# A change to a kernel

A Trainium2 kernel in Tile. Each change is traced through the code before it is run; then its result is given, and at the end why.

## The inputs

From the reference program:

~~~python
kernel_name = 'mk_macaron_d1_jaxref_r4_9d5a06'
~~~

The reference program's inputs, by name, type and shape:

~~~text
L0_attn_x: float32 [4, 1024, 256]
L0_attn_lnq_s: float32 [256]
L0_attn_lnq_b: float32 [256]
L0_attn_Wq: float32 [256, 1024]
L0_attn_bq: float32 [1024]
L0_attn_lnk_s: float32 [256]
L0_attn_lnk_b: float32 [256]
L0_attn_Wk: float32 [256, 1024]
L0_attn_bk: float32 [1024]
L0_attn_lnv_s: float32 [256]
L0_attn_lnv_b: float32 [256]
L0_attn_Wv: float32 [256, 1024]
L0_attn_bv: float32 [1024]
L0_attn_Wo: float32 [1024, 256]
L0_attn_bo: float32 [256]
L0_attn_lnm_s: float32 [256]
L0_attn_lnm_b: float32 [256]
L0_attn_W1: float32 [256, 512]
L0_attn_b1: float32 [512]
L0_attn_W2: float32 [512, 256]
L0_attn_b2: float32 [256]
L0_ffn_gate_W: float32 [256, 8]
L0_ffn_W1: float32 [8, 256, 128]
L0_ffn_b1: float32 [8, 128]
L0_ffn_W2: float32 [8, 128, 256]
L0_ffn_b2: float32 [8, 256]
L0_ffn_Ws1: float32 [256, 128]
L0_ffn_bs1: float32 [128]
L0_ffn_Ws2: float32 [128, 256]
L0_ffn_bs2: float32 [256]
L0_ffn_route_scale: float32 []
~~~

## The kernel

This version passes the check below. Parts that the changes do not touch are left out, as marked.

~~~python
import math
from itertools import chain
import concourse.bass as bass
import concourse.tile as tile
from concourse import mybir, bass_isa
from concourse.masks import make_identity
F32 = mybir.dt.float32
F16 = mybir.dt.float16
BF16 = mybir.dt.bfloat16
I32 = mybir.dt.int32
AF = mybir.ActivationFunctionType
ALU = mybir.AluOpType
AX = mybir.AxisListType
PSUM = bass.MemoryType.PSUM
P = 128
D = 256
S = 1024
NT = S // P
H = 16
HD = 64
NPAIR = H // 2
E = 8
HID = 128
MH = 512
EPS = 1e-5
CX = 4.0
CQK = 8.0
AQK = CX * CQK
CV = 8.0
AV = CX * CV
CWO = 32.0
CW1 = 32.0
CG = 16.0
CW2 = 32.0
# ... lines 35 to 42 stand in the diff
BPT = 2
BPK = 3
LT = 1
LV = 4
class Kernel:
    def __init__(self, tc, a, nb):
        self.tc, self.nc, self.a, self.nb = tc, tc.nc, a, nb
        self.n = 0
        self.fill = []
        self.owed = 0.0
    def tile(self, pool, shape, dt, tag, **kw):
        self.n += 1
# ... lines 55 to 60 stand in the diff
        tc = self.tc
# ... lines 62 to 75 stand in the diff
                first = chain(self.front(0, x0), self.front_ln(0))
                rest = self.setup_attention()
                while True:
                    a = next(first, None)
                    b = next(rest, None)
                    if a is None and b is None:
                        break
            with tc.tile_pool(name="att", bufs=1) as self.ap:
                self.attention()
                self.drain()
    def push(self, rank, g):
        at = len(self.fill)
        while at and self.fill[at - 1][0] > rank:
            at -= 1
        self.fill.insert(at, (rank, g))
        return g
    def pump(self, budget):
        self.owed += budget
        while self.owed > 0 and self.fill:
            item = self.fill[0]
            c = next(item[1], None)
            if c is None:
                self.fill.remove(item)
            else:
                self.owed -= c
        self.owed = min(self.owed, 1.0)
    def drain(self, g=None):
        while self.fill and (g is None or any(x[1] is g for x in self.fill)):
            self.owed = 0.0
            self.pump(0.1)
    def finish(self, g):
        self.fill = [x for x in self.fill if x[1] is not g]
        for _ in g:
            pass
    def split_w(self, src, scale, col, name, width):
        nc = self.nc
        C = src.shape[1]
        if name is None:
            hi = self.tile(self.sp, [P, C, width], F16, "sph", bufs=2)
            lo = self.tile(self.sp, [P, C, width], F16, "spl", bufs=2)
        else:
            hi = self.cp.tile([P, C, width], F16, tag=name + "h", name=name + "h")
            lo = self.cp.tile([P, C, width], F16, tag=name + "l", name=name + "l")
        def go():
            for c in range(C):
                if col is not None:
                    nc.vector.tensor_scalar(src[:, c, :], src[:, c, :], col[:, c:c + 1], scale, ALU.mult, ALU.mult)
                    nc.scalar.copy(hi[:, c, :], src[:, c, :])
                    nc.vector.tensor_tensor(lo[:, c, :], src[:, c, :], hi[:, c, :], ALU.subtract)
                else:
                    nc.scalar.mul(hi[:, c, :], src[:, c, :], scale)
                    nc.vector.scalar_tensor_tensor(lo[:, c, :], src[:, c, :], scale, hi[:, c, :],
                                                   ALU.mult, ALU.subtract)
                yield 0
        return hi, lo, go()
    def split_to(self, src, scale, col, dram, at):
        C, width = src.shape[1:]
        hi, lo, g = self.split_w(src, scale, col, None, width)
# ... lines 134 to 143 stand in the diff
            pass
        return hi, lo
    def cols(self, ap, n, name):
        t = self.cp.tile([P, n], F32, tag=name, name=name)
        self.nc.sync.dma_start(t[:], ap.rearrange("(c p) -> p c", p=P), allow_slow_non_contiguous=True)
        return t
    def load_w(self, ap, c, width):
        t = self.tile(self.sp, [P, c, width], F32, "wload")
        self.nc.sync.dma_start(t[:], ap.rearrange("(c p) n -> p c n", p=P))
        return t
    def bias_cols(self, w, bcol, scale, base, name):
        nc = self.nc
        n = base.shape[1]
        out = self.cp.tile([P, n], F32, tag=name, name=name)
        ps = self.F_()
        for i in range(n):
            for kc in range(2):
                nc.tensor.matmul(ps[:, i:i + 1], w[:, kc, i * P:(i + 1) * P], bcol[:, kc:kc + 1],
                                 start=(kc == 0), stop=(kc == 1))
        nc.vector.tensor_tensor(out[:], ps[:, :n], base[:], ALU.add)
        nc.vector.tensor_scalar(out[:], out[:], scale, None, ALU.mult)
        return out
    def row_bcast(self, ap, n, name):
        t = self.cp.tile([P, n], F32, tag=name, name=name)
        self.nc.sync.dma_start(t[:], ap.rearrange("(o n) -> o n", o=1).broadcast_to([P, n]))
        return t
    def setup_ffn(self):
        nc, a, cp = self.nc, self.a, self.cp
        self.ident = cp.tile([P, P], F32, tag="ident", name="ident")
        make_identity(nc, self.ident[:])
        gw = self.tile(self.sp, [P, 2, E], F32, "gwl", bufs=1)
        nc.sync.dma_start(gw[:], a["gW"].rearrange("(c p) n -> p c n", p=P))
        self.rs = self.row_bcast(a["rs"], 1, "rs")
        wf = self.tile(self.sp, [P, E + 1, 512], F32, "wf", bufs=1)
        for kc in range(2):
            nc.sync.dma_start(wf[:, :E, kc * HID:(kc + 1) * HID],
                              a["W1f"][:, kc * P:(kc + 1) * P, :].rearrange("e p h -> p e h"))
            nc.sync.dma_start(wf[:, E, kc * HID:(kc + 1) * HID], a["Ws1"][kc * P:(kc + 1) * P, :])
        self.b1 = cp.tile([P, E + 1], F32, tag="b1f", name="b1f")
        nc.sync.dma_start(self.b1[:, :E], a["b1f"].rearrange("e p -> p e"), allow_slow_non_contiguous=True)
        nc.sync.dma_start(self.b1[:, E:], a["bs1"].rearrange("(p o) -> p o", o=1), allow_slow_non_contiguous=True)
        nc.sync.dma_start(wf[:, :E, 2 * HID:], a["W2f"].rearrange("e p n -> p e n"))
        nc.sync.dma_start(wf[:, E, 2 * HID:], a["Ws2"])
        b2 = self.tile(self.sp, [E + 1, 1, D], F32, "b2f", bufs=1)
# ... lines 188 to 199 stand in the diff
        nc.vector.scalar_tensor_tensor(self.b2l[:], b2[:, 0, :], CW2, self.b2h[:], ALU.mult, ALU.subtract)
        self.rank = cp.tile([P, NT, E], F32, tag="rank", name="rank")
        nc.gpsimd.iota(self.rank[:], [[0, NT], [-1, E]], base=E, channel_multiplier=0,
                       allow_small_or_imprecise_dtypes=True)
        self.gth = cp.tile([E + 1, S], F16, tag="gth", name="gth")
        self.gtl = cp.tile([E + 1, S], F16, tag="gtl", name="gtl")
        nc.gpsimd.memset(self.gth[:], CG)
        nc.gpsimd.memset(self.gtl[:], 0.0)
    def setup_attention(self):
        nc, a, cp = self.nc, self.a, self.cp
        self.mk = cp.tile([1, 2, P], F16, tag="mk", name="mk")
        nc.gpsimd.memset(self.mk[:], 0.0)
        nc.gpsimd.memset(self.mk[:, 0, P - 1:P], -999.0)
        nc.gpsimd.memset(self.mk[:, 1, 0:1], 1.0 / SEXP)
        self.V = []
        for i in range(2):
            t = cp.tile([P, NT, 2, 129], F16, tag=f"V{i}", name=f"V{i}")
            nc.gpsimd.memset(t[:, :, :, 64:65], 1.0)
# ... lines 218 to 224 stand in the diff
            base = self.cols(a[f"b{n}"], NPAIR, f"b{n}base")
# ... lines 226 to 236 stand in the diff
        s = self.cols(a["lnm_s"], 2, "lnms")
        bc = self.cols(a["lnm_b"], 2, "lnmb")
# ... lines 239 to 247 stand in the diff
        u = self.tile(self.mp, [P, n], F32, "rsq_u", bufs=2)
        nc.vector.tensor_scalar(out.bitcast(I32), v.bitcast(I32), 1, None, ALU.logical_shift_right)
        nc.vector.tensor_scalar(out.bitcast(I32), out.bitcast(I32), -1, 0x5f3759df, ALU.mult, ALU.add)
        for _ in range(4):
            nc.vector.tensor_tensor(u[:], out, out, ALU.mult)
            nc.vector.scalar_tensor_tensor(u[:], u[:], -0.5, v, ALU.mult, ALU.mult)
            nc.vector.scalar_tensor_tensor(out, u[:], 1.5, out, ALU.add, ALU.mult)
    def stats(self, x, res):
        nc = self.nc
        mv = self.tile(self.mp, [P, NT, 2], F32, "mv", bufs=2)
        for t in range(NT):
            st = self.tile(self.mp, [P, 6], F32, "bst", bufs=2)
            nc.vector.bn_stats(st[:], x[:, t, :])
            nc.vector.bn_aggr(mv[:, t, :], st[:])
            if t % 2:
                yield 0.6
        v = self.tile(self.mp, [P, NT], F32, "var", bufs=2)
        nc.vector.tensor_scalar(v[:], mv[:, :, 1], EPS, None, ALU.add)
        r = self.tile(self.mp, [P, NT], F32, "rstd", bufs=2)
        self.rsqrt(r[:], v[:], NT)
        res.append((mv, r))
        yield 0.6
    def transposed(self, x, mv, r, hi, lo):
        nc = self.nc
        for g in range(4):
            xn = self.tile(self.mp, [P, 2, D], F32, "ld", bufs=3)
            for t in range(2):
                i = g * 2 + t
                nc.vector.tensor_scalar(xn[:, t, :], x[:, i, :], mv[:, i, 0:1], r[:, i:i + 1],
                                        ALU.subtract, ALU.mult)
            ps = self.F_()
            pv = ps[:].rearrange("p (k c) -> p k c", k=2)
            for kc in range(2):
                for t in range(2):
                    nc.tensor.transpose(pv[:, kc, t * P:(t + 1) * P], xn[:, t, kc * P:(kc + 1) * P], self.ident[:])
            o = slice(g * 256, g * 256 + 256)
            nc.scalar.copy(hi[:, :, o], pv)
            nc.vector.tensor_tensor(lo[:, :, o], pv, hi[:, :, o], ALU.subtract)
            yield 0.8
    def mm3(self, out, wh, wl, xh, xl, first=True, last=True):
        mm = self.nc.tensor.matmul
        mm(out, wh, xh, start=first, stop=False)
        mm(out, wh, xl, start=False, stop=False)
        mm(out, wl, xh, start=False, stop=last)
    def router(self, xh, xl, slot):
        nc, wk = self.nc, self.mp
        gh, gl = self.gw
        ps = self.F_()
        for t in range(NT):
            o = ps[:, t * E:(t + 1) * E]
            ts = slice(t * P, (t + 1) * P)
            for kc in range(2):
                self.mm3(o, xh[:, kc, ts], xl[:, kc, ts], gh[:, kc, :], gl[:, kc, :],
                         first=(kc == 0), last=(kc == 1))
        sc = self.tile(wk, [P, NT, E], F32, "sc")
        nc.scalar.activation(sc[:], ps[:, :NT * E].rearrange("p (t e) -> p t e", e=E), AF.Exp,
                             scale=-1.0 / (CX * CW1))
        nc.vector.tensor_scalar(sc[:], sc[:], 1.0, None, ALU.add)
        nc.vector.reciprocal(sc[:], sc[:])
        nc.vector.tensor_scalar(sc[:], sc[:], self.rs[:], None, ALU.mult)
        yield 1.6
        tops, ones = [], []
        cur = sc
        for i in range(2):
            m = self.tile(wk, [P, NT], F32, f"top{i}")
            nc.vector.tensor_reduce(m[:], cur[:], AX.X, ALU.max)
            eq = self.tile(wk, [P, NT, E], F32, "eq")
            bc = m[:].unsqueeze(2).to_broadcast([P, NT, E])
            nc.vector.tensor_tensor(eq[:], cur[:], bc, ALU.is_equal)
            nc.vector.tensor_tensor(eq[:], eq[:], self.rank[:], ALU.mult)
            f = self.tile(wk, [P, NT], F32, "first")
            nc.vector.tensor_reduce(f[:], eq[:], AX.X, ALU.max)
            oh = self.tile(wk, [P, NT, E], F32, f"oh{i}")
            nc.vector.tensor_tensor(oh[:], self.rank[:], f[:].unsqueeze(2).to_broadcast([P, NT, E]), ALU.is_equal)
            tops.append(m)
            ones.append(oh)
            if i == 0:
                nxt = self.tile(wk, [P, NT, E], F32, "sc2")
                nc.vector.scalar_tensor_tensor(nxt[:], oh[:], -1e30, sc[:], ALU.mult, ALU.add)
                cur = nxt
            yield 0.6
        den = self.tile(wk, [P, NT], F32, "den")
        nc.vector.tensor_tensor(den[:], tops[0][:], tops[1][:], ALU.add)
        nc.vector.reciprocal(den[:], den[:])
        nc.vector.tensor_scalar(den[:], den[:], CG, None, ALU.mult)
        g = self.tile(wk, [P, NT, E], F32, "gates")
        for i in range(2):
            nc.vector.tensor_tensor(tops[i][:], tops[i][:], den[:], ALU.mult)
            w = tops[i][:].unsqueeze(2).to_broadcast([P, NT, E])
            nc.vector.tensor_tensor(ones[i][:], ones[i][:], w, ALU.mult)
        nc.vector.tensor_tensor(g[:], ones[0][:], ones[1][:], ALU.add)
        yield 0.6
        for g2 in range(2):
            gt = self.tile(wk, [E, 512], F32, "ld", bufs=3)
            ps = self.F_()
            for t in range(4):
                nc.tensor.transpose(ps[:E, t * P:(t + 1) * P], g[:, g2 * 4 + t, :], self.ident[:])
            o = slice(g2 * 512, g2 * 512 + 512)
            nc.scalar.copy(gt[:], ps[:E, :])
            nc.sync.dma_start(self.gd[slot, :, o], gt[:])
            nc.scalar.copy(self.gth[:E, o], gt[:])
            nc.vector.tensor_tensor(self.gtl[:E, o], gt[:], self.gth[:E, o], ALU.subtract)
            yield 0.8
    def ffn(self, x, slot, burst):
        nc, wk = self.nc, self.mp
        res = []
        yield from self.stats(x, res)
        mv, r = res[0]
        nc.vector.tensor_scalar(r[:], r[:], CX, None, ALU.mult)
        xf = self.tile(wk, [P, 2, 2, S], F16, "xF")
        xh, xl = xf[:, 0], xf[:, 1]
        yield from self.transposed(x, mv, r, xh, xl)
        yield from self.router(xh, xl, slot)
# ... lines 361 to 449 stand in the diff
        v = self.tile(mp, [P, NT], F32, "var", bufs=2)
        nc.vector.tensor_tensor(v[:], r1[:], r1[:], ALU.mult)
        nc.vector.tensor_tensor(v[:], v[:], mv[:, :, 1], ALU.mult)
        nc.vector.tensor_scalar(v[:], v[:], EPS, None, ALU.add)
        r2 = self.tile(mp, [P, NT], F32, "rstd2")
        self.rsqrt(r2[:], v[:], NT)
        nc.vector.scalar_tensor_tensor(r2[:], r2[:], CX, r1[:], ALU.mult, ALU.mult)
# ... lines 457 to 486 stand in the diff
                yield 1.3
            st += [hi, lo]
    def stack(self, b, p, j):
        dma = self.nc.sync.dma_start
        qh, ql, kh, kl = self.staged[b, p]
        r = slice(j * 64, j * 64 + 64)
        A = self.tile(self.ap, [P, S], F16, "A", bufs=2)
        C = self.tile(self.ap, [P, S], F16, "C", bufs=2)
        dma(A[0:64, :], qh[r, :])
        dma(A[64:128, :], ql[r, :])
        dma(C[0:64, :], kh[r, :])
        dma(C[64:128, :], kh[r, :])
        self.stacks[b, p, j] = A, C, qh[r, :], kl[r, :]
    def project_v(self, b, p):
# ... lines 501 to 515 stand in the diff
            nc.scalar.copy(vs[:, :, :, 0:64], src)
            nc.vector.tensor_tensor(vs[:, :, :, 65:129], src, vs[:, :, :, 0:64], ALU.subtract)
# ... lines 518 to 527 stand in the diff
                nc.tensor.transpose(ps[:, t * P:(t + 1) * P], att[:, g * 4 + t, :], self.ident[:])
            os = slice(g * 512, g * 512 + 512)
            nc.scalar.activation(hi[:, os], ps[:], AF.Identity, bias=bias, scale=1.0)
            nc.vector.scalar_tensor_tensor(lo[:, os], ps[:], bias, hi[:, os], ALU.add, ALU.subtract)
            yield 0.8
    def scores(self, i):
        nc, ap = self.nc, self.ap
        mm = nc.tensor.matmul
        b, p, j, t = self.chunks[i]
        A, C, qh, kl = self.stacks[b, p, j]
        qs = slice(t * P, (t + 1) * P)
        ps = self.S_()
        for h in range(2):
            mm(ps[:, h * 512:h * 512 + 512], A[:, qs], C[:, h * 512:h * 512 + 512], start=True, stop=False,
               skip_group_check=True)
        if t == 0:
            mm(ps[:, S - P:], self.mk[:, 1, :], self.mk[:, 0, :], start=False, stop=False, skip_group_check=True)
        for h in range(2):
            mm(ps[:, h * 512:h * 512 + 512], qh[:, qs], kl[:, h * 512:h * 512 + 512], start=False, stop=True,
# ... lines 547 to 553 stand in the diff
    def turned(self, i):
        nc = self.nc
        pt = self.live[i]
        pk = self.tile(self.ap, [P, 2, S], F16, "pk", bufs=BPK)
        if HACT[i % len(HACT)]:
            nc.scalar.copy(pk[:, 0], pt[:])
        else:
            nc.vector.tensor_copy(pk[:, 0], pt[:])
        s = PLO * P
        if PLO:
            nc.gpsimd.tensor_tensor(pk[:, 1, :s], pt[:, :s], pk[:, 0, :s], ALU.subtract)
        if PLO < NT:
            nc.vector.tensor_tensor(pk[:, 1, s:], pt[:, s:], pk[:, 0, s:], ALU.subtract)
        pT = self.tile(self.ap, [P, 2 * NT, P], F16, "pT", bufs=NPT)
        nc.sync.dma_start_transpose(pT[:], pk[:].rearrange("p i k -> p (i k)"))
        self.live[i] = pT
    def values(self, i):
        nc, ap = self.nc, self.ap
        mm = nc.tensor.matmul
        b, p, j, t = self.chunks[i]
        pT = self.live.pop(i)
        V = self.V[(b * NPAIR + p) % 2]
        o = self.av[:, t % 4, :]
        for k in range(NT):
            vhi = V[:, k, j, 0:65]
            mm(o[:, 0:65], pT[:, k, :], vhi, start=(k == 0), stop=False, skip_group_check=True)
            mm(o[:, 0:64], pT[:, k, :], V[:, k, j, 65:129], start=False, stop=False, skip_group_check=True)
            mm(o[:, 0:65], pT[:, NT + k, :], vhi, start=False, stop=(k == NT - 1), skip_group_check=True)
        if t == 0 and j == 0:
            self.att[b, p] = self.tile(ap, [P, NT, P], F32, "at")
        if t % 2:
            w = self.av[:, t % 4 - 1:t % 4 + 1, :]
            rc = self.tile(ap, [P, 2], F32, "rc", bufs=2)
            nc.vector.reciprocal(rc[:], w[:, :, 64])
# ... lines 588 to 666 stand in the diff
        nc.vector.tensor_scalar(r[:], r[:], CX, None, ALU.mult)
        xf = self.tile(mp, [P, 2, 2, S], F16, "xF")
        xh, xl = xf[:, 0], xf[:, 1]
        yield from self.transposed(h, mv, r, xh, xl)
        for g in range(4):
            y = self.tile(mp, [P, 2, D], F32, "ld", bufs=3)
            nc.sync.dma_start(y[:], self.x1d[b][g * 256:g * 256 + 256, :].rearrange("(t p) d -> p t d", p=P))
# ... lines 674 to 715 stand in the diff
        yield 0
_MAP = {"x": "L0_attn_x", "gW": "L0_ffn_gate_W", "W1f": "L0_ffn_W1", "b1f": "L0_ffn_b1", "W2f": "L0_ffn_W2",
        "b2f": "L0_ffn_b2", "Ws1": "L0_ffn_Ws1", "bs1": "L0_ffn_bs1", "Ws2": "L0_ffn_Ws2", "bs2": "L0_ffn_bs2",
        "rs": "L0_ffn_route_scale"}
for _n in ("lnq_s", "lnq_b", "Wq", "bq", "lnk_s", "lnk_b", "Wk", "bk", "lnv_s", "lnv_b", "Wv", "bv", "Wo", "bo",
           "lnm_s", "lnm_b", "W1", "b1", "W2", "b2"):
    _MAP[_n] = "L0_attn_" + _n
def kernel(**inputs):
    import numpy as _np
    import concourse.bacc as _bacc
    from concourse.bass_utils import run_bass_kernel_spmd as _run
# ... lines 727 to 740 left out
~~~

## The check

Each version is built for the chip and then run in the instruction-level simulator with its race detector on. The run must end, and the outputs must be finite and agree with the reference within bounds. A version can fail by a data race, a semaphore race, a deadlock, NaN or inf, wrong values, a read of memory that it has not written, or a refusal by the build. The simulator fills memory that was never written with NaN and refuses most reads of bytes that still belong to an earlier tile. Tile gives a tile its slot at its first write; tiles of one tag take their slots in the order in which the code first writes them, while other ready work may be reordered; a deadlock over slots is found when the kernel is built.

## Change 1, to the kernel above

~~~diff
--- before.py
+++ after.py
@@ -35,8 +35,9 @@
 SEXP = 1.0 / (16.0 * AQK * AQK)
 CM = 1024.0
 LOGP = math.log(1024.0)
-FILL = 0.8
-NS = 2
+FILL = (1.2, 1.6, 1.4, 1.4)
+GP = 0
+BWO = 1
 PLO = 8
 HACT = (0,)
 NPT = 3
@@ -55,6 +56,8 @@
         return pool.tile(shape, dt, tag=tag, name=f"{tag}_{self.n}", **kw)
     def S_(self):
         return self.tile(self.psS, [P, 1024], F32, "S")
+    def C_(self):
+        return self.tile(self.psC, [P, 512], F32, "C")
     def F_(self):
         return self.tile(self.psF, [P, 512], F32, "F")
     def run(self):
@@ -62,14 +65,13 @@
         with tc.tile_pool(name="const", bufs=1) as self.cp, \
              tc.tile_pool(name="main", bufs=1) as self.mp, \
              tc.tile_pool(name="dram", bufs=1, space=bass.MemoryType.DRAM) as self.dp, \
-             tc.tile_pool(name="psS", bufs=NS, space=PSUM) as self.psS, \
+             tc.tile_pool(name="psS", bufs=2, space=PSUM) as self.psS, \
              tc.tile_pool(name="psA", bufs=1, space=PSUM) as self.psA, \
-             tc.tile_pool(name="psF", bufs=7 - 2 * NS, space=PSUM) as self.psF:
+             tc.tile_pool(name="psF", bufs=2, space=PSUM) as self.psF, \
+             tc.tile_pool(name="psC", bufs=1, space=PSUM) as self.psC:
             self.x1d = [self.tile(self.dp, [S, D], F32, f"x1d{b}") for b in range(self.nb)]
-            self.yd = [self.tile(self.dp, [S, D], F32, f"yd{b}") for b in range(self.nb)]
             self.gd = self.tile(self.dp, [2 * self.nb, E, S], F32, "gd")
-            self.wd = self.tile(self.dp, [E + 1, P, 2, 512], F16, "wd")
-            self.xa, self.x1, self.h = {}, {}, {}
+            self.xa, self.h = {}, {}
             with tc.tile_pool(name="setup", bufs=3) as self.sp:
                 x0 = self.load_x(0)
                 self.setup_ffn()
@@ -134,10 +136,6 @@
         yield from g
         for i, t in enumerate((hi, lo)):
             self.nc.sync.dma_start(dram[i, :, at:at + C * width].rearrange("p (c n) -> p c n", c=C), t[:])
-    def load_back(self, dram):
-        t = self.tile(self.mp, [P, 2, 8 * D], F16, "wb")
-        self.nc.sync.dma_start(t[:], dram[:].rearrange("i p n -> p i n"))
-        return t
     def split_now(self, *args):
         hi, lo, g = self.split_w(*args)
         for _ in g:
@@ -188,12 +186,11 @@
         nc.sync.dma_start(b2[:E, 0, :], a["b2f"])
         nc.sync.dma_start(b2[E:E + 1, 0, :], a["bs2"].rearrange("(o n) -> o n", o=1))
         self.gw = self.split_now(gw, CW1, None, "gw", E)
-        self.wfs = self.tile(self.sp, [P, E + 1, 2, 512], F16, "wfs", bufs=1)
+        self.wfs = cp.tile([P, E + 1, 2, 512], F16, tag="wfs", name="wfs")
         for e in range(E + 1):
             nc.scalar.mul(self.wfs[:, e, 0, :], wf[:, e, :], CW1)
             nc.vector.scalar_tensor_tensor(self.wfs[:, e, 1, :], wf[:, e, :], CW1, self.wfs[:, e, 0, :],
                                            ALU.mult, ALU.subtract)
-            nc.sync.dma_start(self.wd[e], self.wfs[:, e])
         self.b2h = cp.tile([E + 1, D], F16, tag="b2h", name="b2h")
         self.b2l = cp.tile([E + 1, D], F16, tag="b2l", name="b2l")
         nc.scalar.mul(self.b2h[:], b2[:, 0, :], CW2)
@@ -218,7 +215,8 @@
             self.V.append(t)
         self.av = self.psA.tile([P, 4, P], F32, tag="av", name="av")
         yield 0
-        self.wqkv = []
+        self.wqd = self.tile(self.dp, [NPAIR, P, 3, 2, 2, P], F16, "wqd")
+        self.bqkv = []
         for i, n in enumerate("qkv"):
             s = self.cols(a[f"ln{n}_s"], 2, f"ln{n}s")
             bc = self.cols(a[f"ln{n}_b"], 2, f"ln{n}b")
@@ -226,11 +224,14 @@
             w = self.load_w(a[f"W{n}"], 2, H * HD)
             bias = self.bias_cols(w, bc, AQK if i < 2 else AV, base, f"bias{n}")
             yield 0
-            hi, lo, g = self.split_w(w, CQK if i < 2 else CV, s, f"w{n}", H * HD)
+            hi, lo, g = self.split_w(w, CQK if i < 2 else CV, s, None, H * HD)
             yield from g
-            self.wqkv.append((hi, lo, bias))
+            for l, t in enumerate((hi, lo)):
+                for kc in range(2):
+                    nc.sync.dma_start(self.wqd[:, :, i, l, kc].rearrange("c p n -> p c n"),
+                                      t[:, kc].rearrange("p (c n) -> p c n", c=NPAIR))
+            self.bqkv.append(bias)
         self.wod = self.tile(self.dp, [2, P, 8 * D], F16, "wod")
-        self.mwd = self.tile(self.dp, [2, P, 8 * D], F16, "mwd")
         w = self.load_w(a["Wo"], 8, D)
         self.bo = self.row_bcast(a["bo"], D, "bo")
         yield from self.split_to(w, CWO, None, self.wod, 0)
@@ -239,9 +240,13 @@
         base = self.cols(a["b1"], 4, "b1base")
         w = self.load_w(a["W1"], 2, MH)
         self.mb1 = self.bias_cols(w, bc, 1.0, base, "mb1")
-        yield from self.split_to(w, CW1, s, self.mwd, 0)
+        hi, lo, g = self.split_w(w, CW1, s, "mw1", MH)
+        yield from g
+        self.mw1 = hi, lo
         w = self.load_w(a["W2"], 4, D)
-        yield from self.split_to(w, CW2, None, self.mwd, 4 * D)
+        hi, lo, g = self.split_w(w, CW2, None, "mw2", D)
+        yield from g
+        self.mw2 = hi, lo
         self.mb2 = self.row_bcast(a["b2"], D, "mb2")
     def rsqrt(self, out, v, n):
         nc = self.nc
@@ -361,89 +366,78 @@
         for _ in range(6):
             yield 1.0
         mm = nc.tensor.matmul
-        def weights(e, which):
-            cs = slice(which * 256, which * 256 + 256)
-            if slot == 0:
-                t = self.wfs[:, e, :, cs]
-            else:
-                t = self.tile(wk, [P, 2, 256], F16, f"we{which}", bufs=3)
-                nc.sync.dma_start(t[:], self.wd[e, :, :, cs])
-            return t[:, 0], t[:, 1]
-        def first(half, es):
-            hs = slice(half * 512, half * 512 + 512)
-            ps = self.S_()
-            out = []
-            for i, e in enumerate(es):
-                o = ps[:, i * 512:i * 512 + 512]
-                wh, wl = weights(e, 0)
-                for kc in range(2):
-                    ks = slice(kc * HID, (kc + 1) * HID)
-                    self.mm3(o, wh[:, ks], wl[:, ks], xh[:, kc, hs], xl[:, kc, hs], first=(kc == 0), last=(kc == 1))
-                if e < E:
-                    gb = self.tile(wk, [P, 512], F32, "gb", bufs=2)
-                    nc.sync.dma_start(gb[:], self.gd[slot, e:e + 1, hs].broadcast_to([P, 512]))
-                gp = self.tile(wk, [P, 2, 512], F32, "gp", bufs=2)
-                g, gg = gp[:, 0, :], gp[:, 1, :]
-                nc.scalar.activation(g, o, AF.Gelu, bias=self.b1[:, e:e + 1], scale=1.0 / (CX * CW1))
-                if e < E:
-                    nc.vector.tensor_tensor(gg, gb[:], g, ALU.mult)
-                else:
-                    nc.vector.tensor_scalar(gg, g, CG, None, ALU.mult)
-                hp = self.tile(wk, [P, 2, 512], F16, "hp", bufs=4)
-                nc.scalar.copy(hp[:, 0, :], gg)
-                nc.vector.tensor_tensor(hp[:, 1, :], gg, hp[:, 0, :], ALU.subtract)
-                out.append((e, hp))
-            return out
-        def second(half, acc, hid):
-            for e, hp in hid:
-                wh, wl = weights(e, 1)
-                for t in range(4):
+        def first(q, out):
+            qs = slice(q * 256, q * 256 + 256)
+            u = self.tile(wk, [P, E + 1, 256], F32, "u")
+            for es in ((0, 1), (2, 3), (4, 5), (6, 7), (8,)):
+                ps = self.F_()
+                for i, e in enumerate(es):
+                    o = ps[:, i * 256:i * 256 + 256]
+                    for kc in range(2):
+                        ks = slice(kc * HID, (kc + 1) * HID)
+                        self.mm3(o, self.wfs[:, e, 0, ks], self.wfs[:, e, 1, ks], xh[:, kc, qs], xl[:, kc, qs],
+                                 first=(kc == 0), last=(kc == 1))
+                    nc.scalar.activation(u[:, e, :], o, AF.Gelu if burst else AF.Identity, bias=self.b1[:, e:e + 1],
+                                         scale=1.0 / (CX * CW1))
+                yield 0.65 * len(es)
+            if not burst:
+                nc.scalar.activation(u[:], u[:], AF.Gelu)
+            hp = self.tile(wk, [P, 2, E + 1, 256], F16, "hp")
+            for g in range(4):
+                es = slice(g * 2, g * 2 + 2)
+                gb = self.tile(wk, [P, 2, 256], F32, "gb", bufs=2)
+                nc.sync.dma_start(gb[:], self.gd[slot, es, qs].unsqueeze(0).broadcast_to([P, 2, 256]))
+                (nc.gpsimd if g < GP else nc.vector).tensor_tensor(u[:, es], u[:, es], gb[:], ALU.mult)
+                nc.scalar.copy(hp[:, 0, es], u[:, es])
+                nc.vector.tensor_tensor(hp[:, 1, es], u[:, es], hp[:, 0, es], ALU.subtract)
+                yield 0.3
+            nc.scalar.mul(hp[:, 0, E], u[:, E], CG)
+            nc.vector.scalar_tensor_tensor(hp[:, 1, E], u[:, E], CG, hp[:, 0, E], ALU.mult, ALU.subtract)
+            out.append(hp)
+            yield 0.3
+        def second(q, hp):
+            acc = self.C_()
+            for e in range(E + 1):
+                wh, wl = self.wfs[:, e, 0, 256:], self.wfs[:, e, 1, 256:]
+                for t in range(2):
                     ts = slice(t * P, (t + 1) * P)
                     o = acc[:, t * D:(t + 1) * D]
-                    mm(o, hp[:, 0, ts], wh, start=(e == 0 and t % 2 == 0), stop=False, skip_group_check=True)
-                    mm(o, hp[:, 0, ts], wl, start=False, stop=False, skip_group_check=True)
-                    mm(o, hp[:, 1, ts], wh, start=False, stop=False, skip_group_check=True)
+                    mm(o, hp[:, 0, e, ts], wh, start=(e == 0 and t == 0), stop=False, skip_group_check=True)
+                    mm(o, hp[:, 0, e, ts], wl, start=False, stop=False, skip_group_check=True)
+                    mm(o, hp[:, 1, e, ts], wh, start=False, stop=False, skip_group_check=True)
                     if e == E:
-                        tg = slice(half * 512 + t * P, half * 512 + (t + 1) * P)
+                        tg = slice(q * 256 + t * P, q * 256 + (t + 1) * P)
                         mm(o, self.gth[:, tg], self.b2h[:], start=False, stop=False, skip_group_check=True)
                         mm(o, self.gth[:, tg], self.b2l[:], start=False, stop=False, skip_group_check=True)
                         mm(o, self.gtl[:, tg], self.b2h[:], start=False, stop=True, skip_group_check=True)
-        groups = [(0, 1), (2, 3), (4, 5), (6, 7), (8,)]
-        work = [(h, es) for h in range(2) for es in groups]
-        accs = {}
-        pend = None
-        for item in work + [None]:
-            nxt = None
-            if item is not None:
-                nxt = item, first(*item)
-            if pend is not None:
-                (half, es), hid = pend
-                if es[0] == 0:
-                    accs[half] = self.S_()
-                second(half, accs[half], hid)
-                if es[-1] == E:
-                    xs = x[:, half * 4:half * 4 + 4, :].rearrange("p t d -> p (t d)")
-                    nc.vector.scalar_tensor_tensor(xs, accs[half][:], 0.5 / (CG * CW2), xs, ALU.mult, ALU.add)
-            pend = nxt
-            if not burst:
-                yield 0
-        yield 0
-    def load_x(self, b):
-        x = self.tile(self.mp, [P, NT, D], F32, "x", bufs=2)
+                yield 0.65
+            xs = x[:, q * 2:q * 2 + 2, :].rearrange("p t d -> p (t d)")
+            nc.vector.scalar_tensor_tensor(xs, acc[:], 0.5 / (CG * CW2), xs, ALU.mult, ALU.add)
+        hid = []
+        yield from first(0, hid)
+        for q in range(4):
+            if q < 3:
+                yield from first(q + 1, hid)
+            yield from second(q, hid[q])
+    def load(self, x, a):
         for g in range(2):
             self.nc.sync.dma_start(x[:, g * 4:g * 4 + 4, :],
-                                   self.a["x"][b, g * 512:g * 512 + 512].rearrange("(t p) d -> p t d", p=P))
+                                   a[g * 512:g * 512 + 512].rearrange("(t p) d -> p t d", p=P))
         return x
+    def load_x(self, b):
+        return self.load(self.tile(self.mp, [P, NT, D], F32, "x"), self.a["x"][b])
     def front(self, b, x=None):
-        nc, mp = self.nc, self.mp
+        nc = self.nc
         if x is None:
             x = self.load_x(b)
-        yield from self.ffn(x, 2 * b, b > 0)
+        yield from self.ffn(x, 2 * b, b == 0)
         nc.sync.dma_start(self.x1d[b][:].rearrange("(t p) d -> p t d", p=P), x[:])
-        self.x1[b] = x
+        if b == 0:
+            self.x1 = x
     def front_ln(self, b):
         nc, mp = self.nc, self.mp
-        x = self.x1.pop(b)
+        h = self.tile(mp, [P, NT, D], F32, "h", bufs=2)
+        x = self.x1 if b == 0 else self.load(h, self.x1d[b][:])
         res = []
         yield from self.stats(x, res)
         mv, r1 = res[0]
@@ -457,30 +451,30 @@
         xa = self.tile(mp, [P, 2, 2, S], F16, "xA")
         self.xa[b] = xa
         yield from self.transposed(x, mv, r2, xa[:, 0], xa[:, 1])
-        for g in range(4):
-            y = self.tile(mp, [P, 2, D], F32, "ld", bufs=3)
-            for t in range(2):
-                i = g * 2 + t
-                nc.vector.tensor_scalar(y[:, t, :], x[:, i, :], mv[:, i, 0:1], r1[:, i:i + 1],
-                                        ALU.subtract, ALU.mult)
-                nc.gpsimd.tensor_tensor(y[:, t, :], y[:, t, :], self.bo[:], ALU.add)
-            nc.sync.dma_start(self.yd[b][g * 256:g * 256 + 256, :].rearrange("(t p) d -> p t d", p=P), y[:])
-            yield 0.4
+        for t in range(NT):
+            nc.vector.tensor_scalar(h[:, t, :], x[:, t, :], mv[:, t, 0:1], r1[:, t:t + 1], ALU.subtract, ALU.mult)
+            if t % 2:
+                hv = h[:, t - 1:t + 1]
+                nc.gpsimd.tensor_tensor(hv, hv, self.bo[:].unsqueeze(1).to_broadcast([P, 2, D]), ALU.add)
+                yield 0.4
+        self.h[b] = h
     def project_qk(self, b, p):
         nc = self.nc
         xa = self.xa[b]
         xh, xl = xa[:, 0], xa[:, 1]
-        cs = slice(p * P, (p + 1) * P)
+        w = self.tile(self.mp, [P, 3, 2, 2, P], F16, "wq", bufs=2)
+        nc.sync.dma_start(w[:], self.wqd[p])
+        self.wq[b, p] = w
         st = self.staged[b, p] = []
         for i in range(2):
-            wh, wl, bias = self.wqkv[i]
+            wh, wl, bias = w[:, i, 0], w[:, i, 1], self.bqkv[i]
             hi = self.tile(self.ap, [P, S], F16, "qk"[i] + "hi", bufs=2)
             lo = self.tile(self.ap, [P, S], F16, "qk"[i] + "lo", bufs=2)
             for g in range(2):
                 o = slice(g * 512, g * 512 + 512)
                 ps = self.F_()
                 for kc in range(2):
-                    self.mm3(ps[:], wh[:, kc, cs], wl[:, kc, cs], xh[:, kc, o], xl[:, kc, o],
+                    self.mm3(ps[:], wh[:, kc], wl[:, kc], xh[:, kc, o], xl[:, kc, o],
                              first=(kc == 0), last=(kc == 1))
                 nc.scalar.activation(hi[:, o], ps[:], AF.Identity, bias=bias[:, p:p + 1], scale=1.0)
                 nc.vector.scalar_tensor_tensor(lo[:, o], ps[:], bias[:, p:p + 1], hi[:, o], ALU.add, ALU.subtract)
@@ -501,15 +495,15 @@
         nc = self.nc
         xa = self.xa[b]
         xh, xl = xa[:, 0], xa[:, 1]
-        cs = slice(p * P, (p + 1) * P)
         V = self.V[(b * NPAIR + p) % 2]
-        wh, wl, _ = self.wqkv[2]
+        w = self.wq.pop((b, p))
+        wh, wl = w[:, 2, 0], w[:, 2, 1]
         for g in range(2):
             ps = self.F_()
             for t in range(4):
                 ts = slice((g * 4 + t) * P, (g * 4 + t + 1) * P)
                 for kc in range(2):
-                    self.mm3(ps[:, t * P:(t + 1) * P], xh[:, kc, ts], xl[:, kc, ts], wh[:, kc, cs], wl[:, kc, cs],
+                    self.mm3(ps[:, t * P:(t + 1) * P], xh[:, kc, ts], xl[:, kc, ts], wh[:, kc], wl[:, kc],
                              first=(kc == 0), last=(kc == 1))
             src = ps[:].rearrange("p (t j d) -> p t j d", t=4, j=2)
             vs = V[:, g * 4:g * 4 + 4]
@@ -518,10 +512,10 @@
             yield 1.4
     def att_transposed(self, b, p, att):
         nc = self.nc
-        hi = self.tile(self.ap, [P, S], F16, "aTh", bufs=8)
-        lo = self.tile(self.ap, [P, S], F16, "aTl", bufs=8)
+        hi = self.tile(self.ap, [P, S], F16, "aTh", bufs=4)
+        lo = self.tile(self.ap, [P, S], F16, "aTl", bufs=4)
         self.aT[b, p] = hi, lo
-        bias = self.wqkv[2][2][:, p:p + 1]
+        bias = self.bqkv[2][:, p:p + 1]
         for g in range(2):
             ps = self.F_()
             for t in range(4):
@@ -547,7 +541,7 @@
                skip_group_check=True)
         mx = self.tile(ap, [P, 2], F32, "mx", bufs=4)
         nc.vector.tensor_reduce(mx[:, 0:1], ps[:], AX.X, ALU.max)
-        nc.vector.tensor_scalar(mx[:, 1:2], mx[:, 0:1], -SEXP, LOGP, ALU.mult, ALU.add)
+        nc.scalar.activation(mx[:, 1:2], mx[:, 0:1], AF.Copy, scale=-SEXP, bias=LOGP)
         pt = self.tile(ap, [P, S], F32, "pt", bufs=BPT)
         nc.scalar.activation(pt[:], ps[:], AF.Exp, bias=mx[:, 1:2], scale=SEXP)
         self.live[i] = pt
@@ -588,79 +582,74 @@
             nc.vector.tensor_tensor(self.att[b, p][:, t - 1:t + 1, j * 64:j * 64 + 64], w[:, :, 0:64],
                                     rc[:].unsqueeze(2).to_broadcast([P, 2, 64]), ALU.mult)
     def attention(self):
-        self.staged, self.stacks, self.aT, self.live, self.att = {}, {}, {}, {}, {}
+        self.staged, self.stacks, self.aT, self.live, self.att, self.wq = {}, {}, {}, {}, {}, {}
         self.chunks = [(b, p, j, t) for b in range(self.nb) for p in range(NPAIR) for j in range(2)
                        for t in range(NT)]
         N = len(self.chunks)
         self.finish(self.project_qk(0, 0))
         self.finish(self.project_v(0, 0))
         self.stack(0, 0, 0)
+        fronts = {b: self.push(5, self.front(b)) for b in range(1, min(3, self.nb))}
+        backs = {}
         for i in range(N + LV):
             if i < N:
                 b, p, j, t = self.chunks[i]
                 nxt = (b, p + 1) if p + 1 < NPAIR else (b + 1, 0)
                 more = nxt[0] < self.nb
                 if j == 0 and t == 0:
-                    if i == 0 and b + 1 < self.nb:
-                        self.push(5, self.front(1))
-                    if p + 1 < NPAIR:
+                    if p + 1 == NPAIR and more:
+                        self.drain(fronts[b + 1])
+                        if b - 1 in backs:
+                            self.drain(backs[b - 1])
+                        self.push(1, self.front_ln(b + 1))
+                    if more:
                         qk = self.push(1, self.project_qk(*nxt))
-                    elif more:
-                        self.drain()
-                        self.push(1, self.front_ln(b + 1))
-                        qk = self.push(1, self.project_qk(*nxt))
+                if j == 0 and t == 1:
+                    self.stack(b, p, 1)
                 if j == 0 and t == 6 and more:
                     pv = self.push(3, self.project_v(*nxt))
                 if j == 1 and t == 2 and more:
                     self.drain(qk)
                     self.stack(*nxt, 0)
-                if j == 0 and t == 1:
-                    self.stack(b, p, 1)
                 if j == 1 and t == NT - 1 and more:
                     self.drain(pv)
             if 0 <= i - LT < N:
                 self.turned(i - LT)
             if i < N:
                 self.scores(i)
-            self.pump(FILL)
+            self.pump(FILL[b % len(FILL)])
             if 0 <= i - LV < N:
                 b, p, j, t = self.chunks[i - LV]
                 self.values(i - LV)
                 if t == NT - 1 and j == 1:
                     self.push(2, self.att_transposed(b, p, self.att.pop((b, p))))
+                    if p % 2:
+                        self.push(2, self.outproj(b, p - 1))
                     if p == NPAIR - 1:
-                        self.push(2, self.outproj(b))
-                        self.push(5, self.back(b))
-                        if b + 2 < self.nb:
-                            self.push(5, self.front(b + 2))
-    def outproj(self, b):
+                        backs[b] = self.push(5, self.back(b))
+                        if b + 3 < self.nb:
+                            fronts[b + 3] = self.push(5, self.front(b + 3))
+    def outproj(self, b, p):
         nc, mp = self.nc, self.mp
-        mm = nc.tensor.matmul
-        h = self.tile(mp, [P, NT, D], F32, "x", bufs=2)
-        w = self.load_back(self.wod)
-        wh, wl = (w[:, i, :].rearrange("p (c n) -> p c n", c=8) for i in range(2))
-        aT = [self.aT.pop((b, p)) for p in range(NPAIR)]
+        h = self.h[b]
+        w = self.tile(mp, [P, 2, 2, D], F16, "wo", bufs=BWO)
+        nc.sync.dma_start(w[:], self.wod[:, :, p * D:p * D + 2 * D].rearrange("i p (c n) -> p i c n", c=2))
+        aT = [self.aT.pop((b, p + c)) for c in range(2)]
         for g in range(4):
-            y = self.tile(mp, [P, 2, D], F32, "ld", bufs=3)
-            nc.sync.dma_start(y[:], self.yd[b][g * 256:g * 256 + 256, :].rearrange("(t p) d -> p t d", p=P))
             ps = self.F_()
             for t in range(2):
                 ts = slice((g * 2 + t) * P, (g * 2 + t + 1) * P)
-                for p in range(NPAIR):
-                    self.mm3(ps[:, t * D:(t + 1) * D], aT[p][0][:, ts], aT[p][1][:, ts], wh[:, p, :], wl[:, p, :],
-                             first=(p == 0), last=(p == NPAIR - 1))
-                    if p % 4 == 3:
-                        yield 1.3
-            gs = slice(g * 2, g * 2 + 2)
-            nc.vector.scalar_tensor_tensor(h[:, gs, :], ps[:].rearrange("p (t d) -> p t d", t=2), 1.0 / (AV * CWO),
-                                           y[:], ALU.mult, ALU.add)
-        self.h[b] = h
+                for c in range(2):
+                    self.mm3(ps[:, t * D:(t + 1) * D], aT[c][0][:, ts], aT[c][1][:, ts], w[:, 0, c], w[:, 1, c],
+                             first=(c == 0), last=(c == 1))
+                yield 0.65
+            hv = h[:, g * 2:g * 2 + 2, :].rearrange("p t d -> p (t d)")
+            nc.vector.scalar_tensor_tensor(hv, ps[:], 1.0 / (AV * CWO), hv, ALU.mult, ALU.add)
     def back(self, b):
         nc, mp = self.nc, self.mp
         h = self.h.pop(b)
-        w = self.load_back(self.mwd)
-        w1h, w1l = (w[:, i, :4 * D].rearrange("p (c n) -> p c n", c=2) for i in range(2))
-        w2h, w2l = (w[:, i, 4 * D:].rearrange("p (c n) -> p c n", c=4) for i in range(2))
+        w1h, w1l = self.mw1
+        w2h, w2l = self.mw2
         res = []
         yield from self.stats(h, res)
         mv, r = res[0]
@@ -674,42 +663,44 @@
             hv = h[:, g * 2:g * 2 + 2, :]
             nc.gpsimd.tensor_tensor(hv, hv, y[:], ALU.add)
             nc.gpsimd.tensor_tensor(hv, hv, self.mb2[:].unsqueeze(1).to_broadcast([P, 2, D]), ALU.add)
-            yield 0.4
-        for half in range(2):
-            hs = slice(half * 512, half * 512 + 512)
-            us = [self.tile(mp, [P, 2, 512], F32, "gp", bufs=2) for _ in range(2)]
-            u = [us[c // 2][:, c % 2, :] for c in range(4)]
-            for c in range(4):
-                cs = slice(c * P, (c + 1) * P)
+            yield 0.3
+        def first(q, out):
+            qs = slice(q * 256, q * 256 + 256)
+            u = self.tile(mp, [P, E + 1, 256], F32, "u")
+            for g in range(2):
                 ps = self.F_()
-                for kc in range(2):
-                    self.mm3(ps[:], w1h[:, kc, cs], w1l[:, kc, cs], xh[:, kc, hs], xl[:, kc, hs],
-                             first=(kc == 0), last=(kc == 1))
-                nc.scalar.activation(u[c], ps[:], AF.Identity, bias=self.mb1[:, c:c + 1], scale=1.0 / (CX * CW1))
+                for i in range(2):
+                    c = g * 2 + i
+                    cs = slice(c * P, (c + 1) * P)
+                    o = ps[:, i * 256:i * 256 + 256]
+                    for kc in range(2):
+                        self.mm3(o, w1h[:, kc, cs], w1l[:, kc, cs], xh[:, kc, qs], xl[:, kc, qs],
+                                 first=(kc == 0), last=(kc == 1))
+                    nc.scalar.activation(u[:, c, :], o, AF.Identity, bias=self.mb1[:, c:c + 1], scale=1.0 / (CX * CW1))
                 yield 1.3
-            for v in us:
-                nc.scalar.activation(v[:], v[:], AF.Gelu_apprx_tanh)
-            hid = []
-            for c in range(4):
-                hp = self.tile(mp, [P, 2, 512], F16, "hp", bufs=4)
-                hh, hl = hp[:, 0, :], hp[:, 1, :]
-                nc.scalar.mul(hh, u[c], CG)
-                nc.vector.scalar_tensor_tensor(hl, u[c], CG, hh, ALU.mult, ALU.subtract)
-                hid.append((hh, hl))
-                yield 0.6
-            for tp in range(2):
-                ps = self.F_()
-                for t in range(2):
-                    tt = tp * 2 + t
-                    ts = slice(tt * P, (tt + 1) * P)
-                    for c in range(4):
-                        self.mm3(ps[:, t * D:(t + 1) * D], hid[c][0][:, ts], hid[c][1][:, ts],
-                                 w2h[:, c, :], w2l[:, c, :], first=(c == 0), last=(c == 3))
-                    yield 1.3
-                gs = slice(half * 4 + tp * 2, half * 4 + tp * 2 + 2)
-                hv = h[:, gs, :].rearrange("p t d -> p (t d)")
-                nc.vector.scalar_tensor_tensor(hv, ps[:], 1.0 / (CG * CW2), hv, ALU.mult, ALU.add)
-        yield from self.ffn(h, 2 * b + 1, True)
+            nc.scalar.activation(u[:, :4], u[:, :4], AF.Gelu_apprx_tanh)
+            hp = self.tile(mp, [P, 2, E + 1, 256], F16, "hp")
+            nc.scalar.mul(hp[:, 0, :4], u[:, :4], CG)
+            nc.vector.scalar_tensor_tensor(hp[:, 1, :4], u[:, :4], CG, hp[:, 0, :4], ALU.mult, ALU.subtract)
+            out.append(hp)
+            yield 0.6
+        def second(q, hp):
+            acc = self.C_()
+            for t in range(2):
+                ts = slice(t * P, (t + 1) * P)
+                for c in range(4):
+                    self.mm3(acc[:, t * D:(t + 1) * D], hp[:, 0, c, ts], hp[:, 1, c, ts], w2h[:, c, :], w2l[:, c, :],
+                             first=(c == 0), last=(c == 3))
+                yield 1.3
+            hv = h[:, q * 2:q * 2 + 2, :].rearrange("p t d -> p (t d)")
+            nc.vector.scalar_tensor_tensor(hv, acc[:], 1.0 / (CG * CW2), hv, ALU.mult, ALU.add)
+        hid = []
+        yield from first(0, hid)
+        for q in range(4):
+            if q < 3:
+                yield from first(q + 1, hid)
+            yield from second(q, hid[q])
+        yield from self.ffn(h, 2 * b + 1, b == self.nb - 1)
         for g in range(2):
             nc.sync.dma_start(self.a["out"][b, g * 512:g * 512 + 512].rearrange("(t p) d -> p t d", p=P),
                               h[:, g * 4:g * 4 + 4, :])
~~~

### Trace

1. Hunks in order.
- Constants: `FILL` becomes a tuple; `GP = 0`, `BWO = 1`; `NS` goes.
- `C_()` is a new [P,512] fp32 PSUM tile, tag "C".
- Pools: `psS` 2, `psA` 1, `psF` 2, `psC` 1; `yd` and `wd` go.
- `load_back` goes.
- `wfs` moves to the const pool; its store to `wd` goes.
- `setup_attention`: q/k/v weights are split through "sph"/"spl" and stored to DRAM `wqd`; `mw1` and `mw2` stay in const.
- `ffn`: four quarters of 256 tokens; `first` uses "u", "hp", "gb" and `F_()`; `second` uses `C_()`; the driver loop calls `first(q + 1)` before `second(q)`.
- `load_x`: tag "x" loses `bufs=2`; `front_ln` takes a new tag "h" (bufs=2), reloaded from `x1d`.
- `project_qk`/`project_v`: tag "wq" (bufs=2) loaded from `wqd[p]`.
- "aTh"/"aTl" go from 8 to 4 slots.
- `mx[:, 1:2]` moves to ScalarE with `AF.Copy`.
- `attention`: new `fronts`/`backs` order; `outproj` once per two pairs.
- `outproj`: tag "wo", accumulates into `h`.
- `back`: the same `first`/`second` pattern on "u", "hp", "C".

2. PSUM banks. `psS` takes 2 × [P,1024] fp32 = 2 × 2 = 4 banks. `av` is [P,4,128] fp32 = 2 KiB = 1 bank. `psF` takes 2 and `psC` 1. The total is 8, which equals the 8 banks per partition, as did the old 4 + 1 + 3.

3. SBUF, bytes per partition, for the setup phase.
- Const: `wfs` 9·2·512·2 = 18432; `mw1` and `mw2` 4096 each; `V` 2 × 4128; `gth`/`gtl` 4096; `ident`, `b2h`, `b2l`, `bo`, `mb2`, `mk`, `rank` and columns about 5500. Sum about 44.5 KB. The old q/k/v weights (24576) are gone.
- Main: x 8192, h 16384, xF 8192, xA 8192, ld 6144, u 9216, hp 9216, gb 4096, wq 6144, wo 2048, small tags about 3000. Sum about 81 KB.
- Setup: wf 18432, wload 3 × 8192, sph/spl 4 × 4096, b2f 1024. Sum about 60 KB.
- Total about 186 KB against about 208 KiB usable.
- Attention phase: A/C 8192, q/k hi/lo 16384, pt 8192, pk 12288, pT 12288, at 4096, aT 16384, about 78 KB. With const and main that is about 203 KB against about 208 KiB, more than 5 KiB spare. Space holds.

4. How many slots does "hp" have? The old line was `self.tile(wk, [P, 2, 512], F16, "hp", bufs=4)`. The new line is `hp = self.tile(wk, [P, 2, E + 1, 256], F16, "hp")`, with no `bufs`. `wk` is `self.mp`, and that pool is `tc.tile_pool(name="main", bufs=1)`. The line in `back` is the same, without `bufs`. The tag therefore has one slot.

5. Driver loop by hand, for `front(0, x0)`.
- `first(0, hid)` makes hp0. Its first write is `nc.scalar.copy(hp[:, 0, es], u[:, es])` at g=0, and hp0 takes the only slot.
- q=0: `first(1, hid)` makes hp1 and writes it. Then `second(0, hid[0])` reads hp0 in `mm(o, hp[:, 0, e, ts], wh, ...)`.
- q=1: `first(2)` makes hp2, then `second(1)` reads hp1.
- q=3: only `second(3)` runs.
In code order, hp1 is written before hp0 is read, on one slot. Does that force a cycle?

6. Test of the cycle. hp1's first write waits for the release of hp0, which needs all matmuls of `second(0)`. What do those matmuls wait for?
- hp0 is written by `first(0)`.
- `self.wfs` comes from setup.
- `gth`/`gtl` come from `router`, and `b2h`/`b2l` from setup.
- `acc = self.C_()` is tag "C" in its own pool; it is the first tile of that tag, so its slot is free.
None of these depends on `first(1)`. Tile fixes the order of first writes within a tag and may move other ready work, so `second(0)` can be placed before hp1's first write. The separate `psC` pool matters here: were `acc` an "F" tile, it would queue behind the "F" tiles of `first(1)`.

7. The other tags in that window.
- "F": the five tiles of `first(1)` are released by activations into u1. u1 needs u0's single slot; u0 is last read by the writes of hp0, which have their slot.
- `first(2)`'s "F" tiles wait on u2, which waits on u1, then hp1, then hp0, then `second(0)`. `second(0)` uses no "F".
- "gb" (2 slots) is released by the multiply on `u[:, es]`, which needs no "hp".
- C1 waits on C0's `scalar_tensor_tensor(xs, acc[:], ...)`, which needs only `second(0)`.
- `back` repeats the pattern with the same result.
- Rank-5 generators run one after another at the queue head, so two users of "u"/"hp"/"C" never interleave.
- Higher-rank work interleaved during attention (`project_qk`, `outproj`) takes "F" tiles after stalled ones, but `second(q)` needs none of them.
No cycle is forced.

8. Accumulation in `second`. `start=(e == 0 and t == 0)` clears the bank's bits once. The t=1 group (columns 256:512) finds its bits clear and overwrites, the idiom the Trainium skill gives in "PSUM — Partial Sum Buffer" for disjoint columns. In `back` and `outproj`, the t=1 group starts after t=0 has finished, so clearing bits leaves finished data intact.

9. Tags "x", "h", "xA". x0 is last read in `front_ln(0)` during setup, before `front(1)` loads the single slot. `front_ln(b + 1)` reloads from `x1d` after `self.drain(fronts[b + 1])`. h(b+1) needs h(b-1) released, and `self.drain(backs[b - 1])` traces that first. The in-place normalisation of `h` follows `transposed`, which reads it earlier.

10. Attention order. `outproj(b, p - 1)` is pushed behind `att_transposed(b, p)` at equal rank 2, so `aT` holds both entries at the pop. Rank 2 runs before rank 5, so `back(b)` pops `h` after the last `outproj`. `project_v` (rank 3) pops `wq` after `project_qk` (rank 1). Four "aT" slots cover two live pairs plus the next two. `fronts[3]` is pushed at the end of batch 0, long before its drain.

11. New DMAs. The `wqd` store moves "c p n -> p c n" runs of 128 fp16, hi at l=0 and lo at l=1, matching `w[:, i, 0]`, `w[:, i, 1]`. The `wod` slice `p * D:p * D + 2 * D` picks chunks p and p+1. The `gb` source broadcasts `gd[slot, es, qs]` over partitions; `router` writes all of it first.

12. Operands. `AF.Copy` with `scale=-SEXP, bias=LOGP` computes the same affine value as the old line, with immediate scale and bias. `GP = 0` keeps the gate multiply on VectorE. The GpSimd add reads SBUF only. The Identity-then-Gelu path keeps bias and scale ahead of Gelu.

13. Weighing. No printed line forces a failure. The riskiest new access is hp1's write into the single "hp" slot, ahead of hp0's readers in code order. It is closed by `acc = self.C_()` in its own pool, which leaves `second(q)` free of anything from `first(q + 1)`. A slot deadlock at build is the leading residual risk, followed by a refusal of the Copy operands. The forecast is a pass.

Verdict before the run: it passes the check (chance of passing: 62 in 100).

### Result

The version passed the check.

## Why change 1 passed

A near version deadlocked:

~~~text
DeadlockException: Deadlock detected!
Tile wo_1468_10821 (needed by I-10822, InstDMACopy from kernel.py::635) is waiting for a slot of tag 'wo' of pool 'main' (bufs=1); all of that tag's slots are held by wo_1206_8915.
Tile wq_1295_9596 (needed by I-9597, InstDMACopy from kernel.py::465) is waiting for a slot of tag 'wq' of pool 'main' (bufs=2); all of that tag's slots are held by wq_1075_8056, wq_1159_8629.
Tile x_1013_7685 (needed by I-7686, InstDMACopy from kernel.py::425) is waiting for a slot of tag 'x' of pool 'main' (bufs=1); all of that tag's slots are held by x_1004_7659.
[cut]
~~~

From that version to this one:

~~~diff
--- before.py
+++ after.py
@@ -74,5 +74,5 @@
             self.xa, self.h = {}, {}
             with tc.tile_pool(name="setup", bufs=3) as self.sp:
-                x0 = self.load_x(self.a["x"][0])
+                x0 = self.load_x(0)
                 self.setup_ffn()
                 first = chain(self.front(0, x0), self.front_ln(0))
@@ -420,14 +420,15 @@
                 yield from first(q + 1, hid)
             yield from second(q, hid[q])
-    def load_x(self, a):
-        x = self.tile(self.mp, [P, NT, D], F32, "x")
+    def load(self, x, a):
         for g in range(2):
             self.nc.sync.dma_start(x[:, g * 4:g * 4 + 4, :],
                                    a[g * 512:g * 512 + 512].rearrange("(t p) d -> p t d", p=P))
         return x
+    def load_x(self, b):
+        return self.load(self.tile(self.mp, [P, NT, D], F32, "x"), self.a["x"][b])
     def front(self, b, x=None):
         nc = self.nc
         if x is None:
-            x = self.load_x(self.a["x"][b])
+            x = self.load_x(b)
         yield from self.ffn(x, 2 * b, b == 0)
         nc.sync.dma_start(self.x1d[b][:].rearrange("(t p) d -> p t d", p=P), x[:])
@@ -436,5 +437,6 @@
     def front_ln(self, b):
         nc, mp = self.nc, self.mp
-        x = self.x1 if b == 0 else self.load_x(self.x1d[b][:])
+        h = self.tile(mp, [P, NT, D], F32, "h", bufs=2)
+        x = self.x1 if b == 0 else self.load(h, self.x1d[b][:])
         res = []
         yield from self.stats(x, res)
@@ -450,5 +452,4 @@
         self.xa[b] = xa
         yield from self.transposed(x, mv, r2, xa[:, 0], xa[:, 1])
-        h = self.tile(mp, [P, NT, D], F32, "h", bufs=2)
         for t in range(NT):
             nc.vector.tensor_scalar(h[:, t, :], x[:, t, :], mv[:, t, 0:1], r1[:, t:t + 1], ALU.subtract, ALU.mult)
~~~

The tightest place is the reload in `front_ln`. Tag "x" has one slot, and fronts 1 and 2 are queued together. `self.drain(fronts[b + 1])` calls `pump(0.1)`, which steps into the next generator once the drained one ends. So `front(b + 2)` can already hold "x" when `front_ln(b + 1)` overtakes it at rank 1.

The near version reloaded with `self.load_x(self.x1d[b][:])`, which makes a second "x" tile. The message shows x_1013_7685 waiting on x_1004_7659. The eight tiles between fit "mv", two "bst", "pk", "pT", "S", "mx" and "pt", so the holder is likely the next front's tile; the message is cut and does not say.

The deciding rule is Tile's slot order, applied to the code: tiles of one tag are first written in code order. The holder is released only after the rest of its front. That front's later "bst", "ld" and "F" tiles queue behind those of `front_ln`, which need the blocked load. The "wq" and "wo" waits are likely downstream.

This version reloads with `self.load(h, self.x1d[b][:])` into tag "h" with `bufs=2`, and `self.drain(backs[b - 1])` traces the last readers of h(b-1) beforehand. The kernel before the change had `"x", bufs=2`, no reload, and a full `self.drain()` ahead of `front_ln`.

On a chip. No chip run of this version is shown, and a pass in the simulator leaves that open.

The trace in hindsight. Steps 5 to 7 decided the forecast by clearing the single "hp" slot, and step 9 cleared "h". Step 9 missed that `front(b + 2)` can hold "x" during the reload, which is what the reload into "h" avoids.

Step 13 credits `acc = self.C_()`. The "F" tiles of `first(q + 1)` release into "u" without needing the "hp" tile of `first(q + 1)`, so the need for that pool is not shown (not run). Step 10's `fronts[3]` rests on `nb`, which is left out. Step 12 guessed that the builder accepts an immediate bias on `AF.Copy`. The pass settles that doubt and the slot deadlock, for the build and the simulator only.

To carry over. When a tag drops to one slot and traced generators can overtake each other, check whether a half-traced generator holds that slot while the overtaking one asks for it. Then check whether the holder's remaining tiles queue, in shared tags, behind tiles that need the blocked write.
